# A change to a kernel

A Trainium2 kernel in raw Bass. Each change is traced through the code before it is run; then its result is given, and at the end why.

## The inputs

The reference program's inputs, by name, type and shape:

~~~text
L0_attn_x: float32 [4, 1024, 128]
L0_attn_Wq: float32 [128, 128]
L0_attn_bq: float32 [128]
L0_attn_Wk: float32 [128, 128]
L0_attn_bk: float32 [128]
L0_attn_Wv: float32 [128, 128]
L0_attn_bv: float32 [128]
L0_attn_Wo: float32 [128, 128]
L0_attn_bo: float32 [128]
L0_attn_beta: float32 [16]
L0_attn_t: float32 [16]
L0_attn_ln_w: float32 [128]
L0_attn_ln_b: float32 [128]
L0_ffn_gate_w: float32 [128, 8]
L0_ffn_gate_b: float32 [8]
L0_ffn_expert_w: float32 [8, 128, 128]
L0_ffn_expert_b: float32 [8, 128]
L1_attn_wq: float32 [128, 64]
L1_attn_bq: float32 [64]
L1_attn_wk: float32 [128, 64]
L1_attn_bk: float32 [64]
L1_attn_wv: float32 [128, 64]
L1_attn_bv: float32 [64]
L1_attn_wo: float32 [64, 128]
L1_attn_bo: float32 [128]
L1_ffn_Wq: float32 [128, 128]
L1_ffn_routers: float32 [255, 128]
L1_ffn_leaf_keys: float32 [256, 128]
L1_ffn_leaf_values: float32 [256, 128]
L1_ffn_Wout_w: float32 [128, 128]
L1_ffn_Wout_b: float32 [128]
~~~

## The kernel

This version passes the check below. Parts that the changes do not touch are left out, as marked.

~~~python
from contextlib import ExitStack
import concourse.bass as bass
from concourse import mybir
F32 = mybir.dt.float32
BF16 = mybir.dt.bfloat16
I32 = mybir.dt.int32
ALU = mybir.AluOpType
ACT = mybir.ActivationFunctionType
AX = mybir.AxisListType
P = 128
B, N, D = 4, 1024, 128
TB = N // P
NT = B * TB
H, DH = 16, 8
NH = B * H
# ... lines 16 to 19 left out
E = 8
# ... lines 21 to 30 left out
SLOTS = 3
# ... lines 32 to 40 left out
PAIRS = [(kind, half) for kind in range(2) for half in range(2)]
# ... lines 42 to 47 left out
def uses():
# ... lines 49 to 51 left out
    for b in range(B):
        order += project(b + 1) if b + 1 < B else []
# ... lines 54 to 78 left out
def wait(eng, signal, value):
    if not known(value) or value > 0:
        eng.wait_ge(signal, value)
def alone(eng, passed):
    eng.sem_inc(passed, 1)
def rounds(eng, parts):
    leads = [lead for lead, _ in parts]
    first, last = -max(leads), B - 1 - min(leads)
    for r in range(first, last + 1):
        for lead, part in parts:
            if 0 <= r + lead < B:
                part(r + lead)
def build(nc, a, out):
    with ExitStack() as ctx:
        def sb(name, shape, dt=F32):
            return ctx.enter_context(nc.sbuf_tensor(name, shape, dt))
        w = {}
        w["ident"] = sb("ident", [P, P])
        w["x"] = sb("x_res", [P, NT, D])
        w["wt"] = sb("wt", [P, 4, D])
        w["eps"] = sb("eps", [P, 1])
        w["f"] = sb("f_tokens", [P, B, TB, H, DH])
        w["bo"] = sb("bo_rows", [P, D])
        w["ln_w"] = sb("ln_w_rows", [P, D])
        w["gate"] = sb("gate", [P, E])
        w["gate_b"] = sb("gate_b_rows", [P, E])
        w["experts"] = sb("experts", [P, E, D])
        w["expert_b"] = sb("expert_b", [E, D])
# ... lines 107 to 109 left out
        w["wo1"] = sb("wo1", [DA, D])
        w["bo1"] = sb("bo1_rows", [P, D])
        w["causal"] = sb("causal", [P, P])
        w["router"] = sb("router", [P, NODES])
        w["leaf"] = sb("leaf", [P, 2, D])
        w["bout"] = sb("bout_rows", [P, D])
        for engine in ("dve", "pool", "act", "pe"):
# ... lines 117 to 121 left out
def attend_heads(nc, a, w):
    with ExitStack() as ctx:
        def sb(name, shape, dt=F32):
            return ctx.enter_context(nc.sbuf_tensor(name, shape, dt))
        def ps(name, shape, dt=F32):
            return ctx.enter_context(nc.psum_tensor(name, shape, dt))
        def sem(name):
            return ctx.enter_context(nc.semaphore(name))
# ... lines 130 to 132 left out
        dve_passed, act_passed, pool_passed = w["dve_passed"], w["act_passed"], w["pool_passed"]
        raw = sb("raw_w", [P, 4, D])
        bq, bk = sb("bq_col", [P, 1]), sb("bk_col", [P, 1])
        bv, ln_b = sb("bv_rows", [P, D]), sb("ln_b_rows", [P, D])
# ... lines 137 to 150 left out
        h = sb("h", [P, TB, D])
# ... lines 152 to 154 left out
        tree_raw, tree_t = sb("tree_raw", [P, 6, D]), sb("tree_t", [P, 5, D])
# ... lines 156 to 159 left out
        x_loaded = [sem(f"x{b}_loaded") for b in range(B)]
# ... lines 161 to 188 left out
        def _(sp):
# ... lines 190 to 198 left out
            def load_operands(n):
                slot, done = n % SLOTS, ops_loaded[n % SLOTS]
                for i in range(PARTS):
                    sp.dma_start(qop[i * PARTS * DH:(i + 1) * PARTS * DH, slot, :],
                                 q_parts[n:n + 1, i].to_broadcast([PARTS, DH, N])).then_inc(done, 16)
                sp.dma_start(kop[0:TERMS, slot, :],
                             k_parts[n:n + 1].rearrange("o j d t -> (o j d) t").unsqueeze(0)
                             .to_broadcast([PARTS, PARTS * DH, N])).then_inc(done, 16)
# ... lines 207 to 212 left out
            def load_later():
                routers, leaves = a["L1_ffn_routers"], a["L1_ffn_leaf_values"]
                for dst, src in (
# ... lines 216 to 220 left out
                    (w["gate"][:, :], a["L0_ffn_gate_w"]), (w["gate_b"][:, :], rows_of("L0_ffn_gate_b")),
# ... lines 222 to 230 left out
            def side():
                for b in range(B - 1):
# ... lines 233 to 262 left out
        def _(pe):
            def take(n):
                wait(pe, side_read[n % 2], n // 2)
            def read(n):
                pe.wait_ge(side_read[n % 2], n // 2 + 1)
            def done(mm, n):
                mm.then_inc(side_ready[n % 2], 1)
            def turn_four(n, tile_of):
# ... lines 271 to 273 left out
                done(mm, n)
            def project(b, t0):
# ... lines 276 to 282 left out
                for i, (g, s) in enumerate((g, s) for g in range(2) for s in range(2)):
# ... lines 284 to 289 left out
                    done(pe.matmul(bank(n)[:, :], wt[:, s, :], zt[:, g * HALF:(g + 1) * HALF], start=True, stop=True), n)
                for g in range(2):
# ... lines 292 to 297 left out
                    done(mm, n)
            def prepare(t0):
# ... lines 300 to 306 left out
                done(mm, u[0])
# ... lines 308 to 310 left out
                done(pe.transpose(bank(u[1])[:, P:2 * P], raw[:, 3, :], ident[:, :]), u[1])
# ... lines 312 to 314 left out
                done(pe.matmul(bank(u[2])[:, 0:NODES], tree_raw[:, 5, :],
# ... lines 316 to 319 left out
                for i in range(2):
                    mm = pe.matmul(bank(u[3])[:, i * D:(i + 1) * D], tree_t[:, 2 + i, :], tree_t[:, 4, :], start=True, stop=True)
                done(mm, u[3])
            def side():
                for b in range(B - 1):
# ... lines 325 to 327 left out
            def sigma_scores(g, half):
                slot, keys = g // TB % SLOTS, slice(g % TB * P, (g % TB + 1) * P)
                wait(pe, run_ready, 2 * g - 1 + half)
                pe.matmul(ps_sig[:, half, :], kop[0:SIGMA_ROWS, slot, keys],
                          qop[0:SIGMA_ROWS, slot, half * HALF:(half + 1) * HALF], start=True, stop=True).then_inc(sig_ready, 1)
            def tau_scores(g):
# ... lines 334 to 336 left out
                wait(pe, tau_done, g)
                for half in range(2):
                    mm = pe.matmul(ps_tau[:, half, :], kop[:, head % SLOTS, of * P:(of + 1) * P],
                                   qop[:, head % SLOTS, half * HALF:(half + 1) * HALF], start=True, stop=True)
                mm.then_inc(tau_ready, 1)
            def turn_running(head, half):
                pe.wait_ge(run_ready, 2 * TB * (head + 1) - 1 + half)
                wait(pe, misc_done, MISC[f"run{half}", head])
                for t in range(4):
                    q = half * HALF + t * P
# ... lines 347 to 351 left out
            def turn_sums(of):
                pe.wait_ge(sums_ready, of + 1)
                wait(pe, misc_done, MISC["sums", of])
# ... lines 355 to 357 left out
            def weigh(i):
# ... lines 359 to 361 left out
                if j == 0:
                    wait(pe, sums_ready, of)
# ... lines 364 to 373 left out
                for q, (kind, half) in enumerate(PAIRS):
                    if kind in kinds:
                        weights = tau[:, (i - TB) % TAU_RING] if kind == 0 else sig[:, i % SIG_RING]
                        mm = pe.matmul(ps_acc[32 * q:32 * q + COLS, :], v[:, (of - 1 + kind) % (2 * H), j, :],
                                       weights[:, half * HALF:(half + 1) * HALF], start=j == 0, stop=j == TB - 1)
# ... lines 379 to 415 left out
        def _(dve):
# ... lines 417 to 420 left out
            def done(ins, n):
# ... lines 422 to 424 left out
            def aggregate(z0):
                dve.wait_ge(stats_ready, TB * (z0 + 1))
                alone(dve, dve_passed)
# ... lines 428 to 433 left out
            def project(b, t0):
# ... lines 435 to 445 left out
                for i, (g, s) in enumerate((g, s) for g in range(2) for s in range(2)):
# ... lines 447 to 449 left out
                    wait(dve, low_ready, 4 * b + i - 1)
                    done(dve.scalar_tensor_tensor(out=rest[:, s, :], in0=bank(n)[:, :], scalar=(bq, bk)[s][:, 0:1],
                                                  in1=parts[:, s, 0, :], op0=ALU.add, op1=ALU.subtract), n)
                for g in range(2):
# ... lines 454 to 458 left out
                    done(dve.tensor_tensor(v[:, b % 2 * H:(b % 2 + 1) * H, 4 * g:4 * g + 4, 0:DH].rearrange("p h t d -> p t h d"),
                                           bank(n)[:, :].rearrange("p (t h d) -> p t h d", t=4, h=H),
                                           bv[:, :].rearrange("p (h d) -> p h d", h=H).unsqueeze(1)
                                           .to_broadcast([P, 4, H, DH]), ALU.add), n)
            def side():
                for b in range(B - 1):
                    yield from project(b + 1, b * BATCH_SLOTS)
            turned = ps_misc[:, :].rearrange("p (t g r) -> p t g r", t=4, g=4)
            def magnitude(g, half):
                dve.wait_ge(sig_ready, 2 * g + half + 1)
                if half == 0:
                    wait(dve, pv_done, g - SIG_RING + 1)
                cols = slice(half * HALF, (half + 1) * HALF)
                dve.tensor_scalar(sig[:, g % SIG_RING, cols].bitcast(I32), ps_sig[:, half, :].bitcast(I32),
                                  SIGN_OFF, None, ALU.bitwise_and).then_inc(mag_ready, 1)
            def maximum(g, half):
                cols, of = slice(half * HALF, (half + 1) * HALF), g // TB % 2
                if g % TB == 0:
                    dve.tensor_copy(run[:, of, cols], ps_sig[:, half, :]).then_inc(run_ready, 1)
                else:
                    dve.wait_ge(run_ready, 2 * g - 1 + half)
                    dve.tensor_tensor(run[:, of, cols], ps_sig[:, half, :], run[:, of, cols], ALU.max).then_inc(run_ready, 1)
            def half_maxima(head, half):
                dve.wait_ge(misc_ready, MISC[f"run{half}", head] + 1)
                dve.tensor_reduce(rowmax[:, 4 * half:4 * half + 4],
                                  ps_misc[:, :].rearrange("p (t k) -> p t k", t=4), AX.X, ALU.max).then_inc(misc_done, 1)
            def maxima_rows(head):
                dve.wait_ge(misc_ready, MISC["max", head] + 1)
                wait(dve, mrow_loaded, 32 * head)
# ... lines 488 to 498 left out
            def normed(of):
                return max(0, 2 * of - 1)
            def invert(of):
                dve.wait_ge(misc_ready, MISC["sums", of] + 1)
                wait(dve, norm_step, normed(of))
                dve.reciprocal(rden[:, :, :], turned[:, :, :, DH]).then_inc(norm_step, 1)
            def divide(of):
                dve.wait_ge(norm_step, normed(of) + 1)
                if of < NH:
                    ins = dve.tensor_tensor(result(of), turned[:, :, 2:4, 0:DH], over(2), ALU.mult)
# ... lines 509 to 512 left out
            def complete(of):
                dve.wait_ge(norm_step, normed(of) + 2)
                dve.tensor_tensor(result(of - 1), turned[:, :, 0:2, 0:DH], result(of - 1), ALU.add).then_inc(misc_done, 1)
# ... lines 516 to 525 left out
            dve.tensor_copy(wt[:, 0:3, :], ps_tau[:, 0, 0:3 * D].rearrange("p (i d) -> p i d", i=3)).then_inc(wt_ready, 1)
# ... lines 527 to 565 left out
        def _(act):
# ... lines 567 to 570 left out
            def done(ins, n):
                ins.then_inc(side_read[n % 2], 1)
            def take_rstd(z0):
# ... lines 574 to 576 left out
                act.activation(rstd[:, :], lnv[:, :], ACT.Exp, scale=-0.5).then_inc(rstd_ready, 1)
            def normal(z0, b, g):
                act.wait_ge(shift_ready, z0 + 1)
                alone(act, act_passed)
                for t in range(4 * g, 4 * g + 4):
                    ins = act.activation(h[:, t, :], xt(b, t), ACT.Identity, bias=shift[:, t:t + 1], scale=rstd[:, t:t + 1])
                ins.then_inc(z_ready, 1)
            def copy_turned(n, g):
                arrived(n)
                done(act.activation(zt[:, g * HALF:(g + 1) * HALF], bank(n)[:, :], ACT.Copy), n)
            def project(b, t0):
# ... lines 588 to 599 left out
                def high(i):
# ... lines 601 to 603 left out
                    wait(act, stored, 16 * 2 * PARTS * (2 * b + g))
                    act.activation(parts[:, s, 0, :], bank(n)[:, :], ACT.Identity, bias=(bq, bk)[s][:, 0:1]).then_inc(hi_ready, 1)
                def middle(i):
                    g, s = pairs[i]
                    read(u(f"{'qk'[s]}{g}"))
                    act.activation(parts[:, s, 1, :], rest[:, s, :], ACT.Copy).then_inc(mid_ready, 1)
# ... lines 610 to 621 left out
            def prepare(t0):
# ... lines 623 to 625 left out
                done(act.activation(tree_t[:, 0:4, :].rearrange("p i d -> p (i d)"), bank(u[0])[:, :], ACT.Copy), u[0])
                yield t0 + 3
                arrived(u[1])
                act.activation(tree_t[:, 4, :], bank(u[1])[:, 0:P], ACT.Copy)
                done(act.activation(wt[:, 3, :], bank(u[1])[:, P:2 * P], ACT.Copy), u[1])
                yield t0 + 5
                arrived(u[2])
                done(act.activation(w["router"][:, :], bank(u[2])[:, 0:NODES], ACT.Copy), u[2])
                yield t0 + 7
                arrived(u[3])
                done(act.activation(w["leaf"][:, :, :].rearrange("p i d -> p (i d)"), bank(u[3])[:, 0:2 * D], ACT.Copy), u[3])
            def side():
                for b in range(B - 1):
# ... lines 639 to 653 left out
            def invert(c):
                act.wait_ge(ln_done, c + 1)
                act.activation(chunk(c), chunk(c), ACT.Exp, scale=-1.0).then_inc(sig_done, 1)
            def tau_weights(g):
                act.wait_ge(tau_ready, g + 1)
                wait(act, pv_done, g - TAU_RING + TB + 1 if g >= TAU_RING else 0)
                act.activation(tau[:, g % TAU_RING, :], ps_tau[:, :, :].rearrange("p h q -> p (h q)"),
                               ACT.Exp, scale=float(DH) ** -0.5).then_inc(tau_done, 1)
# ... lines 662 to 689 left out
        def _(pool):
            def project(b, t0):
                z0 = b
                for g in range(2):
# ... lines 694 to 696 left out
                    pool.tensor_tensor(xs(b, g), xs(b, g), hs, ALU.add).then_inc(x_step, 1)
# ... lines 698 to 701 left out
                for g in range(2):
                    yield t0 + 19 + g
                    pool.wait_ge(x_step, 4 * b + 2 + g)
                    pool.tensor_tensor(xs(b, g), xs(b, g), ln_b[:, :].unsqueeze(1).to_broadcast([P, 4, D]), ALU.add)\
                        .then_inc(x_step, 1)
            def side():
                for b in range(B - 1):
                    yield from project(b + 1, b * BATCH_SLOTS)
            def grow(g):
                pool.wait_ge(mag_ready, 2 * g + 2)
                wait(pool, sq_ready, pooled(max(0, g - GROWN_RING + 1)))
                alone(pool, pool_passed)
                pool.tensor_scalar(grown[:, g % GROWN_RING, :], sig[:, g % SIG_RING, :], 1.0, shape[:, g // TB % H, 0:1],
                                   ALU.mult, ALU.add).then_inc(grown_ready, 1)
            beside = Beside(side())
            pool.memset(ident[:, :], 0.0).then_inc(ident_step, 1)
            pool.wait_ge(ident_step, 1)
            pool.affine_select(out=ident[:, :], in_=ident[:, :], compare_op=ALU.not_equal, fill=1.0,
                               base=0, pattern=[[-1, P]], channel_multiplier=1).then_inc(ident_step, 1)
            pool.memset(eps[:, :], EPS).then_inc(pool_set, 1)
            pool.memset(v[:, :, :, DH:COLS], 2.0).then_inc(pool_set, 1)
            pool.memset(w["causal"][:, :], 0.0).then_inc(pool_set, 1)
            pool.wait_ge(pool_set, 3)
            pool.affine_select(out=w["causal"][:, :], in_=w["causal"][:, :], compare_op=ALU.is_ge,
                               fill=MASKED * float(DA) ** 0.5, base=0, pattern=[[-1, P]], channel_multiplier=1)\
                .then_inc(pool_set, 1)
            for _ in project(0, 0):
                pass
            pool.wait_ge(shape_step, 3)
            grow(0)
            for g in range(TILES):
                if g + 1 < TILES and (g + 1) % OF != WHOLE:
                    grow(g + 1)
                beside.upto(g)
                if g % OF == WHOLE:
                    continue
                pool.wait_ge(grown_ready, pooled(g + 1))
                t = grown[:, g % GROWN_RING, :]
                pool.tensor_tensor(sig[:, g % SIG_RING, :], t, t, ALU.mult).then_inc(sq_ready, 1)
                beside.upto(g + 0.5)
def take_stats(dve, tile_of, stats, mv, stats_ready, mv_ready, before, passed):
    for t in range(TB):
        dve.bn_stats(stats[:, t, :], tile_of(t)).then_inc(stats_ready, 1)
    dve.wait_ge(stats_ready, before + TB)
    alone(dve, passed)
    for t in range(TB):
        dve.bn_aggr(mv[:, t, :], stats[:, t, :]).then_inc(mv_ready, 1)
def take_rstd(act, w, mv, lnv, rstd, mv_ready, ln_ready, rstd_ready, turn):
    act.wait_ge(mv_ready, turn * TB + TB)
    act.activation(lnv[:, :], mv[:, :, 1], ACT.Ln, bias=w["eps"][:, 0:1]).then_inc(ln_ready, 1)
    act.wait_ge(ln_ready, turn + 1)
    act.activation(rstd[:, :], lnv[:, :], ACT.Exp, scale=-0.5).then_inc(rstd_ready, 1)
def take_shift(dve, mv, rstd, shift, rstd_ready, shift_ready, turn):
    dve.wait_ge(rstd_ready, turn + 1)
    dve.scalar_tensor_tensor(out=shift[:, :], in0=mv[:, :, 0], scalar=-1.0, in1=rstd[:, :],
                             op0=ALU.mult, op1=ALU.mult).then_inc(shift_ready, 1)
def normal_tiles(act, w, out, tile_of, rstd, shift, shift_ready, done, turn):
    act.wait_ge(shift_ready, turn + 1)
    alone(act, w["act_passed"])
    for t in range(TB):
        act.activation(out[:, t, :], tile_of(t), ACT.Identity, bias=shift[:, t:t + 1],
                       scale=rstd[:, t:t + 1]).then_inc(done, 1)
def four(rows):
    return rows[:, :].unsqueeze(1).to_broadcast([P, 4, rows.shape[-1]])
def mix_experts(nc, w):
    with ExitStack() as ctx:
        def sb(name, shape, dt=F32):
            return ctx.enter_context(nc.sbuf_tensor(name, shape, dt))
        def sem(name):
            return ctx.enter_context(nc.semaphore(name))
        turned_sb = sb("turned_sb", [P, 2, N])
        y = sb("y", [P, TB, D])
        yn = sb("y_normed", [P, TB, D])
        z = sb("z", [P, TB, D])
        stats = sb("stats_m", [P, 2, TB, 6])
        mv = sb("mv_m", [P, 2, TB, 2])
        lnv = sb("lnv_m", [P, 2, TB])
        rstd = sb("rstd_m", [P, 2, TB])
        lg = sb("gate_logits", [P, TB, E])
        top = sb("gate_max", [P, TB])
        prob = sb("gate_prob", [P, TB, E])
        total = sb("gate_sum", [P, 2, TB])
        inv = sb("gate_inverse", [P, 2, TB])
        kept = sb("gate_kept", [P, TB, E])
# ... lines 786 to 791 stand in the diff
        turned, turned_read = sem("m_turned"), sem("m_turned_read")
        y_ready, y_biased = sem("y_ready"), sem("y_biased")
        stats_ready, mv_ready = [sem(f"m_stats{i}") for i in range(2)], [sem(f"m_mv{i}") for i in range(2)]
        ln_ready, rstd_ready = [sem(f"m_ln{i}") for i in range(2)], [sem(f"m_rstd{i}") for i in range(2)]
        yn_ready, x_step, x_ready, z_ready = sem("yn_ready"), sem("x_step"), sem("m_x_ready"), sem("m_z_ready")
# ... lines 797 to 802 stand in the diff
            return w["x"][:, bass.ds(b * TB + t, 1), :].rearrange("p o d -> p (o d)")
        @block.scalar
        def _(act):
            def take_weights(b):
                wait(act, bias_ready, b * TB)
                for g in range(2):
                    act.wait_ge(turned, b * 3 * TB + (2 * TB + 4 * (g + 1)))
                    act.activation(weight_t[:, g * HALF:(g + 1) * HALF], ps_t[0:E, g, :], ACT.Copy)\
                       .then_inc(turned_read, 1)
            def take_turned(b, use, read, before):
                for g in range(2):
                    act.wait_ge(turned, b * 3 * TB + (use * TB + 4 * (g + 1)))
# ... lines 815 to 829 stand in the diff
                return w["f"][:, bass.ds(b, 1), t, :, :].rearrange("p o h d -> p (o h d)")
            def project(b):
                wait(pe, turned_read, b * 6)
                for t in range(TB):
                    pe.transpose(ps_t[:, t // 4, (t % 4) * P:(t % 4 + 1) * P], ft(b, t), w["ident"][:, :]).then_inc(turned, 1)
                wait(pe, bias_added, b * 2)
                for t in range(TB):
                    if t % 4 == 0:
                        pe.wait_ge(turned_read, b * 6 + (1 + t // 4))
                    pe.matmul(ps_y[:, t // 4, (t % 4) * P:(t % 4 + 1) * P], turned_sb[:, 0, t * P:(t + 1) * P],
                              w["wt"][:, 3, :], start=True, stop=True).then_inc(y_ready, 1)
            def gate(b):
                for t in range(TB):
                    pe.wait_ge(z_ready, b * TB + (t + 1))
                    pe.transpose(ps_t[:, t // 4, (t % 4) * P:(t % 4 + 1) * P], z[:, t, :], w["ident"][:, :])\
                      .then_inc(turned, 1)
                pe.wait_ge(y_biased, b * 2 + 2)
                for t in range(TB):
                    if t % 4 == 0:
                        pe.wait_ge(turned_read, b * 6 + (3 + t // 4))
                    pe.matmul(ps_y[:, 0, t * E:(t + 1) * E], turned_sb[:, 1, t * P:(t + 1) * P], w["gate"][:, :],
                              start=True, stop=True).then_inc(gate_ready, 1)
# ... lines 852 to 858 stand in the diff
                return part
            def biases(b):
                pe.wait_ge(gate_step, b * GATE + GATE)
                for t in range(TB):
                    pe.transpose(ps_t[0:E, t // 4, (t % 4) * P:(t % 4 + 1) * P], weight[:, t, :], w["ident"][:, :])\
                      .then_inc(turned, 1)
                for t in range(TB):
                    if t % 4 == 0:
                        pe.wait_ge(turned_read, b * 6 + (5 + t // 4))
                    pe.matmul(ps_y[:, t // 4, (t % 4) * P:(t % 4 + 1) * P], weight_t[:, t * P:(t + 1) * P],
                              w["expert_b"][:, :], start=True, stop=True).then_inc(bias_ready, 1)
            rounds(pe, [(0, experts(0)), (0, biases), (0, experts(1)), (1, project), (0, experts(2)),
                        (0, experts(3)), (1, gate)])
        @block.gpsimd
# ... lines 873 to 879 stand in the diff
                alone(pool, w["pool_passed"])
                pool.tensor_tensor(yn[:, :, :], yn[:, :, :], each(w["ln_w"]), ALU.mult).then_inc(x_step, 1)
# ... lines 882 to 887 stand in the diff
                wait(dve, yn_ready, b * TB)
                for g in range(2):
                    dve.wait_ge(y_ready, b * TB + 4 * (g + 1))
                    dve.tensor_tensor(y[:, 4 * g:4 * g + 4, :], ps_y[:, g, :].rearrange("p (t d) -> p t d", t=4),
                                      four(w["bo"]), ALU.add).then_inc(y_biased, 1)
                dve.wait_ge(y_biased, b * 2 + 2)
                take_stats(dve, lambda t: y[:, t, :], stats[:, 0], mv[:, 0], stats_ready[0], mv_ready[0], b * TB,
                           w["dve_passed"])
                dve.wait_ge(mv_ready[0], b * TB + TB)
                dve.wait_ge(rstd_ready[0], b + 1)
                wait(dve, x_ready, b)
                for t in range(TB):
                    dve.tensor_scalar(yn[:, t, :], y[:, t, :], mv[:, 0, t, 0:1], rstd[:, 0, t:t + 1],
                                      ALU.subtract, ALU.mult).then_inc(yn_ready, 1)
            def normalise(b):
                dve.wait_ge(x_ready, b + 1)
                alone(dve, w["dve_passed"])
                take_stats(dve, lambda t: xt(b, t), stats[:, 1], mv[:, 1], stats_ready[1], mv_ready[1], b * TB,
                           w["dve_passed"])
                dve.wait_ge(mv_ready[1], b * TB + TB)
                dve.wait_ge(rstd_ready[1], b + 1)
                for t in range(TB):
                    dve.tensor_scalar(z[:, t, :], xt(b, t), mv[:, 1, t, 0:1], rstd[:, 1, t:t + 1],
                                      ALU.subtract, ALU.mult).then_inc(z_ready, 1)
            def gate(b):
                step = [0]
                def then(ins):
                    ins.then_inc(gate_step, 1)
                    step[0] += 1
                    dve.wait_ge(gate_step, b * GATE + step[0])
                def each(v):
                    return v.unsqueeze(2).to_broadcast([P, TB, E])
                dve.wait_ge(gate_ready, b * TB + TB)
                then(dve.tensor_tensor(lg[:, :, :], ps_y[:, 0, 0:TB * E].rearrange("p (t e) -> p t e", t=TB),
                                       w["gate_b"][:, :].unsqueeze(1).to_broadcast([P, TB, E]), ALU.add))
                then(dve.tensor_reduce(top[:, :], lg[:, :, :], AX.X, ALU.max))
                then(dve.tensor_tensor(lg[:, :, :], lg[:, :, :], each(top[:, :]), ALU.subtract))
                dve.wait_ge(exp_ready, b + 1)
                then(dve.tensor_reduce(total[:, 0, :], prob[:, :, :], AX.X, ALU.add))
                then(dve.reciprocal(inv[:, 0, :], total[:, 0, :]))
                then(dve.tensor_tensor(prob[:, :, :], prob[:, :, :], each(inv[:, 0, :]), ALU.mult))
                then(dve.scalar_tensor_tensor(out=kept[:, :, :], in0=prob[:, :, :], scalar=THRESHOLD, in1=prob[:, :, :],
                                              op0=ALU.is_ge, op1=ALU.mult))
                then(dve.tensor_reduce(total[:, 1, :], kept[:, :, :], AX.X, ALU.add))
                then(dve.scalar_tensor_tensor(out=guard[:, :], in0=total[:, 1, :], scalar=0.0, in1=total[:, 1, :],
                                              op0=ALU.is_equal, op1=ALU.add))
                then(dve.reciprocal(inv[:, 1, :], guard[:, :]))
                then(dve.tensor_tensor(weight[:, :, :], kept[:, :, :], each(inv[:, 1, :]), ALU.mult))
# ... lines 936 to 948 stand in the diff
                                                     scalar=weight[:, t, e:e + 1], in1=xt(b, t),
                                                     op0=ALU.mult, op1=ALU.add).then_inc(e_step, 1)
# ... lines 951 to 957 stand in the diff
                    dve.tensor_tensor(xs, xs, ps_y[:, g, :].rearrange("p (t d) -> p t d", t=4), ALU.add)\
                       .then_inc(bias_added, 1)
            rounds(dve, [(0, experts(0)), (0, biases), (0, experts(1)), (1, project), (0, experts(2)),
                         (1, normalise), (0, experts(3)), (1, gate)])
def attend_causal(nc, w):
    with ExitStack() as ctx:
        def sb(name, shape, dt=F32):
            return ctx.enter_context(nc.sbuf_tensor(name, shape, dt))
        def ps(name, shape, dt=F32):
            return ctx.enter_context(nc.psum_tensor(name, shape, dt))
        def sem(name):
            return ctx.enter_context(nc.semaphore(name))
        stats, mv = sb("stats_c", [P, TB, 6]), sb("mv_c", [P, TB, 2])
        lnv, rstd = sb("lnv_c", [P, TB]), sb("rstd_c", [P, TB])
        z = sb("z_c", [P, TB, D])
        zt = sb("z_turned", [P, N])
        qk = sb("qk_c", [DA, 2, N])
        v = sb("v_c", [P, TB, DA])
        top, shift = sb("top_c", [P, TB]), sb("shift_c", [P, TB])
        prob = sb("prob_c", [P, 2, N])
        total, inv = sb("total_c", [P, TB]), sb("inverse_c", [P, TB])
        prob_t = sb("prob_t", [P, 2, N])
        mixed = sb("mixed", [P, 2, DA])
        mixed_t = sb("mixed_t", [DA, 2, P])
        ps_s = ps("ps_cs", [P, 2, 2, HALF])
        ps_t = ps("ps_ct", [P, 2, HALF])
        ps_o = ps("ps_co", [P, HALF])
        ps_x = ps("ps_cx", [P, HALF])
        stats_ready, mv_ready, ln_ready, rstd_ready = sem("c_stats"), sem("c_mv"), sem("c_ln"), sem("c_rstd")
        z_ready, turned, zt_ready = sem("c_z"), sem("c_turned"), sem("c_zt")
        proj_ready, qk_ready, v_ready, v_done = sem("c_proj"), sem("c_qk"), sem("c_v"), sem("c_v_done")
        s_ready, masked, max_step = sem("c_scores"), sem("c_masked"), sem("c_max")
        exp_ready, p_turned, p_copied = sem("c_exp"), sem("c_p_turned"), sem("c_p_copied")
        o_ready, inv_ready, mixed_ready = sem("c_out"), sem("c_inverse"), sem("c_mixed")
        m_turned, m_copied, add_ready, x_done = sem("c_m_turned"), sem("c_m_copied"), sem("c_add"), sem("c_x_done")
        x_biased = sem("c_x_biased")
        EARLY = 6
        block = ctx.enter_context(nc.Block())
        def xt(b, t):
            return w["x"][:, bass.ds(b * TB + t, 1), :].rearrange("p o d -> p (o d)")
        @block.vector
        def _(dve):
            def normalise(b):
                take_stats(dve, lambda t: xt(b, t), stats, mv, stats_ready, mv_ready, b * TB, w["dve_passed"])
                dve.wait_ge(mv_ready, b * TB + TB)
                dve.wait_ge(rstd_ready, b + 1)
                wait(dve, turned, b * TB)
                for t in range(TB):
                    dve.tensor_scalar(z[:, t, :], xt(b, t), mv[:, t, 0:1], rstd[:, t:t + 1],
                                      ALU.subtract, ALU.mult).then_inc(z_ready, 1)
            def weigh(b, i):
                dve.wait_ge(exp_ready, b * TB + (i + 1))
                dve.reciprocal(inv[:, i:i + 1], total[:, i:i + 1]).then_inc(inv_ready, 1)
                dve.wait_ge(inv_ready, b * TB + (i + 1))
                dve.wait_ge(o_ready, b * TB + (i + 1))
                dve.tensor_scalar(mixed[:, i % 2, :], ps_o[:, 0:DA], inv[:, i:i + 1], None, ALU.mult)\
                   .then_inc(mixed_ready, 1)
            def add(b, i):
                dve.wait_ge(x_biased, b * 2 + (1 if i < 4 else 2))
                dve.wait_ge(add_ready, b * TB + (i + 1))
                dve.tensor_tensor(xt(b, i), xt(b, i), ps_x[:, 0:D], ALU.add).then_inc(x_done, 1)
            def turned_half(b, i, g):
                n = min(4, i + 1 - 4 * g)
                dve.wait_ge(p_turned, b * 12 + (sum(1 + (k >= 4) for k in range(i)) + (g + 1)))
                dve.tensor_copy(prob_t[:, i % 2, g * HALF:g * HALF + n * P], ps_t[:, g, 0:n * P]).then_inc(p_copied, 1)
            def steps(b, tiles):
                for i in tiles:
                    dve.wait_ge(s_ready, b * TB + (i + 1))
                    diagonal = ps_s[:, i % 2, i // 4, (i % 4) * P:(i % 4 + 1) * P]
                    dve.tensor_tensor(diagonal, diagonal, w["causal"][:, :], ALU.add).then_inc(masked, 1)
                    dve.wait_ge(masked, b * TB + (i + 1))
                    dve.tensor_reduce(top[:, i:i + 1],
                                      ps_s[:, i % 2, :, :].rearrange("p f k -> p (f k)")[:, 0:(i + 1) * P],
                                      AX.X, ALU.max).then_inc(max_step, 1)
                    dve.wait_ge(max_step, b * 2 * TB + (2 * i + 1))
                    dve.tensor_scalar(shift[:, i:i + 1], top[:, i:i + 1], -float(DA) ** -0.5, None, ALU.mult)\
                       .then_inc(max_step, 1)
                    if i >= 1:
                        for g in range(1 + (i - 1) // 4):
                            turned_half(b, i - 1, g)
                    if i >= 2:
                        weigh(b, i - 2)
                    if i >= 3:
                        add(b, i - 3)
            def begin(b):
                dve.wait_ge(v_ready, b * TB + TB)
                dve.tensor_tensor(v[:, :, :], ps_x[:, :].rearrange("p (t d) -> p t d", t=TB),
                                  w["bv1"][:, :].unsqueeze(1).to_broadcast([P, TB, DA]), ALU.add).then_inc(v_done, 1)
                steps(b, range(EARLY))
            def end(b):
# ... lines 1048 to 1050 left out
                for i in (TB - 2, TB - 1):
                    weigh(b, i)
                    add(b, i - 1)
                add(b, TB - 1)
                dve.wait_ge(x_done, b * TB + TB)
            rounds(dve, [(0, begin), (1, normalise), (0, end)])
        @block.scalar
        def _(act):
            def mixed_half(b, i):
                act.wait_ge(m_turned, b * TB + (i + 1))
                act.activation(mixed_t[:, i % 2, :], ps_x[0:DA, P:2 * P], ACT.Copy).then_inc(m_copied, 1)
            def steps(b, tiles):
                for i in tiles:
                    act.wait_ge(max_step, b * 2 * TB + (2 * i + 2))
                    act.activation(prob[:, i % 2, 0:(i + 1) * P],
                                   ps_s[:, i % 2, :, :].rearrange("p f k -> p (f k)")[:, 0:(i + 1) * P], ACT.Exp,
                                   bias=shift[:, i:i + 1], scale=float(DA) ** -0.5, accum_out=total[:, i:i + 1])\
# ... lines 1068 to 1075 left out
            def begin(b):
                for g in range(2):
                    act.wait_ge(turned, b * TB + 4 * (g + 1))
                    act.activation(zt[:, g * HALF:(g + 1) * HALF], ps_t[:, g, :], ACT.Copy).then_inc(zt_ready, 1)
# ... lines 1080 to 1090 left out
            rounds(act, [(0, begin), (1, rstd_of), (0, end)])
        @block.gpsimd
        def _(pool):
            for b in range(B):
                pool.wait_ge(z_ready, b * TB + TB)
                for g in range(2):
                    xs = w["x"][:, bass.ds(b * TB + 4 * g, 4), :]
                    pool.tensor_tensor(xs, xs, four(w["bo1"]), ALU.add).then_inc(x_biased, 1)
        @block.tensor
        def _(pe):
            for b in range(B):
# ... lines 1102 to 1148 left out
                def turn_mixed(i):
                    pe.wait_ge(mixed_ready, b * TB + (i + 1))
                    pe.wait_ge(x_done, b * TB + i)
                    alone(pe, w["pe_passed"])
                    pe.transpose(ps_x[0:DA, P:2 * P], mixed[:, i % 2, :], w["ident"][:, :]).then_inc(m_turned, 1)
                def project(i):
                    pe.wait_ge(m_copied, b * TB + (i + 1))
                    pe.matmul(ps_x[:, 0:D], mixed_t[:, i % 2, :], w["wo1"][:, :], start=True, stop=True)\
# ... lines 1157 to 1174 left out
def descend_tree(nc, w, out):
    with ExitStack() as ctx:
        def sb(name, shape, dt=F32):
            return ctx.enter_context(nc.sbuf_tensor(name, shape, dt))
        def ps(name, shape, dt=F32):
            return ctx.enter_context(nc.psum_tensor(name, shape, dt))
        def sem(name):
            return ctx.enter_context(nc.semaphore(name))
        stats, mv = sb("stats_d", [P, TB, 6]), sb("mv_d", [P, TB, 2])
        lnv, rstd = sb("lnv_d", [P, TB]), sb("rstd_d", [P, TB])
        z = sb("z_d", [P, TB, D])
        zt = sb("zt_d", [P, N])
        right = sb("right", [P, B, TB, LEAVES])
# ... lines 1188 to 1203 left out
        def _(dve):
            def normalise(b):
# ... lines 1206 to 1208 left out
                wait(dve, turned, b * TB)
# ... lines 1210 to 1212 left out
            def descend(b):
                dve.wait_ge(right_ready, b * 4 + 4)
                wait(dve, leaf_turned, b * 4)
                for d in range(DEPTH):
# ... lines 1217 to 1219 left out
                    if d == 0:
                        dve.tensor_copy(new[:, :, :, 1], g).then_inc(level, 1)
                        dve.tensor_scalar(new[:, :, :, 0], g, -1.0, 1.0, ALU.mult, ALU.add).then_inc(level, 1)
# ... lines 1223 to 1228 left out
            def add(b):
                for g in range(2):
# ... lines 1231 to 1233 left out
                    dve.tensor_tensor(xs, xs, ps_x[:, g, :].rearrange("p (t d) -> p t d", t=4), ALU.add)\
                       .then_inc(x_done, 1)
            rounds(dve, [(1, normalise), (0, descend), (-1, add)])
        @block.scalar
        def _(act):
            def branch(b):
                take_rstd(act, w, mv, lnv, rstd, mv_ready, ln_ready, rstd_ready, b)
                for g in range(2):
                    act.wait_ge(turned, b * TB + 4 * (g + 1))
                    act.activation(zt[:, g * HALF:(g + 1) * HALF], ps_t[:, g, :], ACT.Copy).then_inc(zt_ready, 1)
                for g in range(4):
                    act.wait_ge(logit_ready, b * TB + 2 * (g + 1))
                    alone(act, w["act_passed"])
# ... lines 1247 to 1249 left out
            def take_leaves(b):
                for g in range(4):
                    act.wait_ge(leaf_turned, b * 4 + (g + 1))
                    act.activation(reach_t[:, 2 * g:2 * g + 2, :, :].rearrange("p t i d -> p (t i d)"),
                                   ps_l[:, g % 2, :], ACT.Copy).then_inc(leaf_copied, 1)
            rounds(act, [(1, branch), (0, take_leaves)])
        @block.gpsimd
        def _(pool):
            for b in range(B):
                pool.wait_ge(z_ready, b * TB + TB)
                for g in range(2):
                    xs = w["x"][:, bass.ds(b * TB + 4 * g, 4), :]
                    pool.tensor_tensor(xs, xs, four(w["bout"]), ALU.add).then_inc(x_biased, 1)
        @block.tensor
        def _(pe):
            def logits(b):
                wait(pe, zt_ready, b * 2)
# ... lines 1267 to 1270 left out
                for t in range(TB):
                    if t % 4 == 0:
                        pe.wait_ge(zt_ready, b * 2 + (1 + t // 4))
                    if t % 2 == 0:
                        wait(pe, right_ready, b * 4 + max(t // 2 - 1, 0))
# ... lines 1276 to 1278 left out
            def leaves(b):
                pe.wait_ge(level, b * LEVELS + LEVELS)
                last = reach[(DEPTH - 1) % 2]
                for g in range(4):
                    wait(pe, leaf_copied, b * 4 + max(g - 1, 0))
# ... lines 1284 to 1288 left out
                wait(pe, x_done, b * 2)
# ... lines 1290 to 1295 left out
            rounds(pe, [(1, logits), (0, leaves)])
        @block.sync
        def _(sp):
            for b in range(B):
# ... lines 1300 to 1302 left out
            sp.wait_ge(stored, 16 * B)
# ... lines 1304 to 1307 left out
def kernel(**inputs):
# ... lines 1309 to 1317 left out
    out = nc.dram_tensor("out", (B, N, D), F32, kind="ExternalOutput").ap()
# ... lines 1319 to 1321 left out
~~~

## The check

Each version is built for the chip and then run in the instruction-level simulator with its race detector on. The run must end, and the outputs must be finite and agree with the reference within bounds. A version can fail by a data race, a semaphore race, a deadlock, NaN or inf, wrong values, a read of memory that it has not written, or a refusal by the build. The simulator fills memory that was never written with NaN and refuses most reads of bytes that still belong to an earlier tile. The race detector takes semaphore waits and drains, with what follows from them, as order. Queue order serves between TensorE's matmuls and transposes, except in the row-tile case below; on another engine it does not order a compute instruction's write after an earlier compute instruction's read, whatever the distance. It also counts as data races, when nothing orders them, two engines on one PSUM bank and 32-partition quadrant, reads included; two matmuls from different row tiles of one tiling mode into one bank and quadrant; and two Pool instructions in which different Q7 cores both read or both write the same 16 partitions, the cores being counted from each operand's start partition. A wait on an engine's compute instruction covers its earlier compute instructions. Most reads of SBUF or PSUM bytes last written under another tensor's name are refused, padding included.

## Change 1, to the kernel above

~~~diff
--- before.py
+++ after.py
@@ -786,6 +786,7 @@
         guard = sb("gate_guard", [P, TB])
         weight = sb("gate_weight", [P, TB, E])
         weight_t = sb("gate_weight_t", [E, N])
+        scaled = sb("expert_scaled", [P, 2, 2, D])
         ps_t = ctx.enter_context(nc.psum_tensor("ps_mt", [P, 2, HALF], F32))
         ps_y = ctx.enter_context(nc.psum_tensor("ps_my", [P, 2, HALF], F32))
         ps_e = ctx.enter_context(nc.psum_tensor("ps_me", [P, 2, 2, HALF], F32))
@@ -797,6 +798,8 @@
         gate_ready, gate_step, exp_ready = sem("gate_ready"), sem("gate_step"), sem("gate_exp")
         bias_ready, bias_added = sem("expert_bias_ready"), sem("expert_bias_added")
         e_ready, e_step = sem("e_ready"), sem("e_step")
+        scaled_ready, scaled_summed, scaled_added = sem("e_scaled_ready"), sem("e_scaled_summed"), sem("e_scaled_added")
+        OWN = 6
         GATE = 11
         block = ctx.enter_context(nc.Block())
         def xt(b, t):
@@ -815,15 +818,29 @@
                     wait(act, read, before)
                     act.activation(turned_sb[:, use, g * HALF:(g + 1) * HALF], ps_t[:, g, :], ACT.Copy)\
                        .then_inc(turned_read, 1)
-            def normal_and_gate(b):
+            def scale(pair):
+                def part(b):
+                    act.wait_ge(gate_step, b * GATE + GATE)
+                    wait(act, scaled_added, b * 4 + pair)
+                    for half in range(2):
+                        for t in (2 * pair, 2 * pair + 1):
+                            act.wait_ge(e_ready, b * 2 * TB + (4 * pair + 2 * half + t % 2 + 1))
+                            e = 4 * half + 3
+                            act.activation(scaled[:, t % 2, half, :], ps_e[:, t % 2, half, 3 * D:4 * D], ACT.Copy,
+                                           scale=weight[:, t, e:e + 1]).then_inc(scaled_ready, 1)
+                return part
+            def first_norm(b):
                 take_turned(b, 0, y_ready, b * TB)
                 take_rstd(act, w, mv[:, 0], lnv[:, 0], rstd[:, 0], mv_ready[0], ln_ready[0], rstd_ready[0], b)
+            def second_norm(b):
                 take_rstd(act, w, mv[:, 1], lnv[:, 1], rstd[:, 1], mv_ready[1], ln_ready[1], rstd_ready[1], b)
+            def gate(b):
                 take_turned(b, 1, e_ready, b * 2 * TB)
                 act.wait_ge(gate_step, b * GATE + 3)
                 act.activation(prob[:, :, :], lg[:, :, :], ACT.Exp).then_inc(exp_ready, 1)
             act.preload_act_table_set("natural_log_exp_and_others")
-            rounds(act, [(0, take_weights), (1, normal_and_gate)])
+            rounds(act, [(0, scale(0)), (0, take_weights), (0, scale(1)), (1, first_norm), (0, scale(2)), (1, second_norm),
+                         (0, scale(3)), (1, gate)])
         @block.tensor
         def _(pe):
             def ft(b, t):
@@ -852,7 +869,8 @@
             def experts(pair):
                 def part(b):
                     for half in range(2):
-                        wait(pe, e_step, b * TB * E + max(0, 2 * E * (pair - 1) + E * (half + 1)))
+                        wait(pe, e_step, b * TB * OWN + max(0, 2 * OWN * (pair - 1) + OWN * (half + 1)))
+                        wait(pe, scaled_ready, b * 2 * TB + max(0, 4 * (pair - 1) + 2 * (half + 1)))
                         for t in (2 * pair, 2 * pair + 1):
                             pe.matmul(ps_e[:, t % 2, half, :], turned_sb[:, 1, t * P:(t + 1) * P],
                                       w["experts"][:, 4 * half:4 * half + 4, :], start=True, stop=True).then_inc(e_ready, 1)
@@ -873,7 +891,7 @@
         def _(pool):
             def each(rows):
                 return rows[:, :].unsqueeze(1).to_broadcast([P, TB, D])
-            for b in range(B):
+            def normed(b):
                 xs = w["x"][:, bass.ds(b * TB, TB), :]
                 pool.wait_ge(yn_ready, b * TB + TB)
                 pool.wait_ge(x_ready, b)
@@ -882,6 +900,20 @@
                 pool.wait_ge(x_step, b + 1)
                 alone(pool, w["pool_passed"])
                 pool.tensor_tensor(xs, xs, yn[:, :, :], ALU.add).then_inc(x_ready, 1)
+            def add_scaled(pair):
+                def part(b):
+                    pool.wait_ge(scaled_ready, b * 2 * TB + 4 * pair + 4)
+                    alone(pool, w["pool_passed"])
+                    pool.tensor_tensor(scaled[:, :, 0, :], scaled[:, :, 0, :], scaled[:, :, 1, :], ALU.add)\
+                        .then_inc(scaled_summed, 1)
+                    pool.wait_ge(scaled_summed, b * 4 + pair + 1)
+                    pool.wait_ge(bias_added, b * 2 + 2)
+                    pool.wait_ge(e_step, b * TB * OWN + 2 * OWN * (pair + 1))
+                    alone(pool, w["pool_passed"])
+                    two = w["x"][:, b * TB + 2 * pair:b * TB + 2 * pair + 2, :]
+                    pool.tensor_tensor(two, two, scaled[:, :, 0, :], ALU.add).then_inc(scaled_added, 1)
+                return part
+            rounds(pool, [(0, add_scaled(0)), (0, add_scaled(1)), (1, normed), (0, add_scaled(2)), (0, add_scaled(3))])
         @block.vector
         def _(dve):
             def project(b):
@@ -936,13 +968,13 @@
                 assert step[0] == GATE
             def experts(pair):
                 def part(b):
-                    done = 2 * E * pair
+                    done = 2 * OWN * pair
                     if pair == 1:
                         dve.wait_ge(bias_added, b * 2 + 2)
-                    for e in range(E):
+                    for e in (0, 1, 2, 4, 5, 6):
                         for t in (2 * pair, 2 * pair + 1):
                             if e > 0:
-                                dve.wait_ge(e_step, b * TB * E + (done - 1))
+                                dve.wait_ge(e_step, b * TB * OWN + (done - 1))
                             if e % 4 == 0:
                                 dve.wait_ge(e_ready, b * 2 * TB + (4 * pair + 2 * (e // 4) + t % 2 + 1))
                             dve.scalar_tensor_tensor(out=xt(b, t), in0=ps_e[:, t % 2, e // 4, (e % 4) * D:(e % 4 + 1) * D],
@@ -951,7 +983,7 @@
                             done += 1
                 return part
             def biases(b):
-                dve.wait_ge(e_step, b * TB * E + 2 * E)
+                dve.wait_ge(e_step, b * TB * OWN + 2 * OWN)
                 for g in range(2):
                     dve.wait_ge(bias_ready, b * TB + 4 * (g + 1))
                     xs = w["x"][:, bass.ds(b * TB + 4 * g, 4), :]
~~~

### Trace

1. The diff, hunk by hunk.
- Hunk 1: new SBUF tensor `scaled` [P, 2, 2, D], 2 KiB per partition.
- Hunk 2: semaphores `scaled_ready`, `scaled_summed`, `scaled_added`; `OWN = 6`.
- Hunk 3: ScalarE gains `scale(pair)`, which reads `ps_e[:, t % 2, half, 3 * D:4 * D]` and `weight` and writes `scaled`. `normal_and_gate` becomes `first_norm`, `second_norm`, `gate`, with a new order in `rounds`.
- Hunk 4: TensorE `experts` waits on `e_step` with OWN and also on `scaled_ready`.
- Hunks 5 and 6: the Pool loop becomes `normed(b)` plus `add_scaled(pair)`, which writes `scaled` and `w["x"]`.
- Hunk 7: VectorE `experts` handles experts 0, 1, 2, 4, 5, 6 only.
- Hunk 8: VectorE `biases` waits on 2 * OWN.

2. Space and legality. `scaled` adds 2 x 2 x 128 x 4 = 2048 bytes per partition; the total cannot be formed from the printed lines, and the growth is small. ScalarE may read PSUM and write SBUF. `scale=weight[:, t, e:e + 1]` is a [P, 1] fp32 operand, a form the Trainium skill's ScalarE page allows. The Pool operands `scaled` and `w["x"]` are both SBUF, with shapes [P, 2, D] on each side.

3. Counts on `e_step`. VectorE makes 6 experts x 2 tiles = 12 increments per pair and 48 per batch, which equals TB * OWN. Expert order 0, 1, 2 gives 6 for half 0, then 4, 5, 6 gives 12.
- PE pair 1 half 0 waits for max(0, 0 + 6) = 6, and half 1 for 12.
- Pair 3 half 1 waits for 24 + 12 = 36, which is the end of pair 2.
- For b = 1, pair 0, half 0 gives 48 + max(0, -12 + 6) = 48, the end of batch 0.
The `done - 1` wait for e > 0 covers the write of the same tile two instructions earlier: at e = 1, t = 0, `done` is 2, so the wait for 1 covers the write at e = 0, t = 0. The first expert of half 1 is 4, and 4 % 4 == 0 keeps its `e_ready` wait.

4. Counts on `scaled_ready`. ScalarE makes 2 halves x 2 tiles = 4 per pair and 16 per batch, which is 2 * TB. PE pair 1 half 0 waits for 2, and half 1 for 4. Pair 3 half 1 waits for 8 + 4 = 12. For b = 1, pair 0 waits for 16. ScalarE goes half 0 tiles, then half 1 tiles, and PE issues the same way: `e_ready` 4 * pair + 2 * half + t % 2 + 1 gives 1, 2, 3, 4. So PE does not overwrite a bank before either reader has finished with it.

5. Does anything deadlock? Round -1: PE runs project(0), gate(0); ScalarE runs first_norm(0), second_norm(0), gate(0); Pool runs normed(0); VectorE runs project, normalise, gate for 0. The orders agree.
Round 0:
- ScalarE scale(0) needs `gate_step` 11 and `e_ready` 1 to 4, from PE experts(0).
- take_weights needs the `biases` transposes, which PE issues after experts(0).
- scale(1) needs `scaled_added` 1. Pool add_scaled(0) needs `scaled_ready` 4, `bias_added` 2 and `e_step` 12; VectorE supplies the last two after experts(0) and biases, and those need take_weights, already issued.
- PE experts(1) needs `e_step` up to 12 and `scaled_ready` up to 4, both reached; project(1) then feeds first_norm(1).
- scale(2) needs `scaled_added` 2, and add_scaled(1) stands before normed(1) on Pool.
- second_norm(1) needs VectorE normalise(1), after experts(2) and normed(1), whose inputs all come earlier.
- scale(3) needs `scaled_added` 3, from add_scaled(2), which needs `scaled_ready` 12 and `e_step` 36.
- gate(1) needs `e_ready` 16 from PE experts(3).
Every wait is met by something placed earlier, so no cycle appears.

6. Is `scaled` reused safely? scale(pair) rewrites all four blocks after `scaled_added` = b * 4 + pair, raised by the Pool add that reads `scaled[:, :, 0, :]`. That add waited for `scaled_summed`, the only other reader. For b = 1, pair 0 the wait is 4, the end of batch 0. Closed.

7. Is `w["x"]` ordered between Pool and VectorE? For pair 0, Pool waits for `bias_added` 2 and `e_step` 12, so both VectorE writers of tiles 0 and 1 have finished. VectorE experts(1) then touches tiles 2 and 3 only. Pool adds to pair 1 after `e_step` 24. Batch 1 is prepared in other rows. Closed by `pool.wait_ge(bias_added, b * 2 + 2)` and `pool.wait_ge(e_step, b * TB * OWN + 2 * OWN * (pair + 1))`.

8. Can VectorE gate(1) overwrite `weight` while scale(3) of batch 0 reads it? VectorE gate(1) starts at `gate_ready` 16, from PE matmuls that wait for `turned_read` 6 + 3 = 9. That increment comes from ScalarE gate(1), queued after scale(3), and by the check a wait on an engine's compute instruction covers its earlier compute instructions. Ordered.

9. Who else touches the bank that `scale` reads? `ps_e` is [P, 2, 2, HALF] in fp32. With HALF * 4 = 2048 bytes, each (t % 2, half) is exactly one PSUM bank, all four experts of a half sharing it. For b = 0, pair 0, half 0, t = 0:
- PE writes bank (0, 0) whole, giving `e_ready` 1.
- VectorE, e = 0, t = 0: `dve.wait_ge(e_ready, ...)` with value 1, then reads `ps_e[:, 0, 0, 0:D]`, all 128 partitions.
- ScalarE, scale(0): `act.wait_ge(e_ready, ...)` with value 1, then reads `ps_e[:, 0, 0, 3 * D:4 * D]`, all 128 partitions.
Columns differ, but the bank and all four quadrants are the same.

10. Does some other wait order those two reads? On the ScalarE side, `gate_step` 11 is VectorE's gate(0), which lies before experts(0), and `wait(act, scaled_added, 0)` emits nothing. Neither comes after VectorE's expert reads. On the VectorE side, experts(0) waits on `e_step` and `e_ready` only; neither `scaled_ready` nor `scaled_added` appears in any printed VectorE line. So neither read precedes the other. The Trainium skill's PSUM page says ScalarE-read against VectorE-read on one bank and quadrant collides even at disjoint columns, and the hardware does not arbitrate.

11. A middle and a last trip. Pair 1, half 1, t = 3: both engines wait for `e_ready` 4 + 2 + 1 + 1 = 8 and read bank (1, 1). ScalarE's extra wait, `scaled_added` 1, covers VectorE's pair 0 reads only. Pair 3 repeats it with `e_ready` 16 and `scaled_added` 3. The pattern recurs in every pair and batch; the `scaled_ready` wait on PE protects the matmul's overwrite and does not order these two reads.

12. Values. Experts 3 and 7 are weighted by `weight` at e = 4 * half + 3, summed over halves and added once to x, so the arithmetic is complete apart from rounding order.

13. Weighing. Semaphore counts, buffer reuse and queue orders close. The unordered ScalarE and VectorE reads of one `ps_e` bank remain, independent of schedule, and the check counts them as a race. The first is met in batch 0, pair 0. The forecast is a data race by PSUM bank conflict.

Verdict before the run: it fails with a data race (chance of passing: 4 in 100).

### Result

The version failed with a data race.

~~~text
PsumBankConflict: PSUM bank conflict (core 0): DVE READ(ps_me) and the earlier Activation READ(ps_me) both use PSUM bank 4, partitions 0-31, and nothing orders them: the earlier instruction is Activation instruction #1160 and engine DVE is only synchronized with Activation instructions through #1159.
Prior Instruction I-20694 : ACT Activation wait:S[e_ready]>=1 out=[dt.float32@expert_scaled_set:[[512, 128], [1, 128]]] in=[dt.float32@ps_me_set+384:[[2048, 128], [1, 128]], 0, dt.float32@gate_weight_set+3:[[64, 128], [1, 1]], 0] func=ActivationFunctionType.Copy  update:S[e_scaled_ready]++1
Current Instruction I-21572 : DVE TensorScalarPtr wait:S[e_ready]>=1 out=[dt.float32@x_res_set:[[4096, 128], [1, 128]]] in=[dt.float32@ps_me_set:[[2048, 128], [1, 128]], dt.float32@gate_weight_set:[[64, 128], [1, 1]], dt.float32@x_res_set:[[4096, 128], [1, 128]]] op0=AluOpType.mult reverse0=False op1=AluOpType.add reverse1=False apply_transpose=False is_tensor_scalar_addr=False is_scalar_tensor_tensor=True is_tensor_tensor_scan=False negate_second_output=False  update:S[e_step]++1
~~~

## Trying a fix

Steps 9 to 11 found this fault. ACT I-20694, reading `ps_me_set+384`, and DVE I-21572 share bank 4 behind only `e_ready` 1. The repair here places ScalarE's read after VectorE's three-expert group; `e_step` counts that group, while PE already holds the overwrite for both readers.

~~~diff
--- before.py
+++ after.py
@@ -824,4 +824,5 @@
                     wait(act, scaled_added, b * 4 + pair)
                     for half in range(2):
+                        act.wait_ge(e_step, b * TB * OWN + (2 * OWN * pair + OWN * (half + 1)))
                         for t in (2 * pair, 2 * pair + 1):
                             act.wait_ge(e_ready, b * 2 * TB + (4 * pair + 2 * half + t % 2 + 1))
~~~

In batch 0, pair 0, the new waits are 6 and 12, each after VectorE's last read of that half's banks. VectorE's next-pair reads follow ScalarE's through `scaled_ready` and `e_ready`. The new risk is deadlock, but scale(2) follows first_norm(1) and scale(3) follows second_norm(1), matching VectorE's needs before its experts(2) and experts(3). No space is added. A second fault hidden by the early stop remains possible; a pass is likely. Chance of passing: 88 in 100.

The patched version passed the check.

The pass confirms that the added order satisfies the check without a deadlock; the patched version was not run on a chip. The patch cures the fault. "behind only `e_ready` 1" is loose about ScalarE, which also waits for `gate_step`. Tile 0 waits one VectorE instruction longer than its own bank needs. Given up is the overlap of the two reads within a half. A `scaled_ready` wait in VectorE `experts` is another place, untested.

## Why change 1 failed

The rule comes from the check and the Trainium skill's PSUM page: two engines must not use one bank and quadrant unordered, reads and disjoint columns included. Before the change, only VectorE read `ps_e`, and its `e_step` count held back the next matmul.

A run on a chip could go wrong wherever the two reads overlap in time: that page measured ScalarE-read against VectorE-read as raising `PSUM_COLLISION` and mostly returning wrong data. This kernel on a chip was not run.

The trace in hindsight. The forecast was right. Step 10 decided it, on the bank found in step 9: neither engine's waits order the two reads. The message names that very pair.

Recounted: `e_step` 12 per pair and 48 per batch, `scaled_ready` 4 and 16, the waits 36, 12 and 9, and `e_ready` 8 and 16 in step 11.

Step 9 took HALF * 4 as 2048 bytes without a printed HALF; the message's partition step of 2048 elements for [2, 2, HALF] gives HALF = 512.

The patched version keeps the queue orders, the Pool additions and the reuse of `scaled`, so the closings of steps 5 to 8 and the values of step 12 stand under the check.

To carry over. When part of the reading of a PSUM tile moves to a second engine, compute each slice's bank and look for a wait between the two readers; a shared wait on the producing matmul does not order them, even at disjoint columns.
